# A change to a kernel

A Trainium2 kernel in raw Bass. Each change is traced through the code before it is run; then its result is given, and at the end why.

## The inputs

The reference program's inputs, by name, type and shape:

~~~text
x: float32 [8, 512, 256]
itok_B_0_8: int32 [8]
condB_tauraws: float32 [8]
cond_256: float32 [8, 64]
condB_bn2: float32 [8]
cond_1024: float32 [8, 256]
L0_cond_W1: float32 [10, 256, 64]
L0_cond_b1: float32 [10, 64]
L0_cond_W2: float32 [10, 64, 256]
L0_cond_b2: float32 [10, 256]
L0_cond_gamma: float32 [10, 256]
L0_cond_beta: float32 [10, 256]
L0_ffn_Wg: float32 [8, 256]
L0_ffn_W1: float32 [8, 256, 1024]
L0_ffn_b1: float32 [8, 1024]
L0_ffn_W2: float32 [8, 1024, 256]
L0_ffn_b2: float32 [8, 256]
L1_cond_tau_ctx: float32 []
L1_cond_Wg: float32 [256, 512]
L1_cond_bg: float32 [256]
L1_cond_Wn1: float32 [64, 256]
L1_cond_bn1: float32 [64]
L1_cond_Wsoma: float32 [256, 256]
L1_cond_bsoma: float32 [256]
L1_cond_Wtemp: float32 [256, 256]
L1_cond_btemp: float32 [256]
L1_cond_Wout: float32 [256, 256]
L1_cond_gamma: float32 [256]
L1_cond_beta: float32 [256]
L1_ffn_router_w: float32 [64, 256]
L1_ffn_w_gate: float32 [64, 256, 192]
L1_ffn_w_up: float32 [64, 256, 192]
L1_ffn_w_down: float32 [64, 192, 256]
L1_ffn_ws_gate_up: float32 [256, 384]
L1_ffn_ws_down: float32 [192, 256]
~~~

## The kernel

This version passes the check below. Parts that the changes do not touch are left out, as marked.

~~~python
from contextlib import ExitStack
import concourse.bass as bass
from concourse import mybir
F32 = mybir.dt.float32
F32R = mybir.dt.float32r
BF16 = mybir.dt.bfloat16
I32 = mybir.dt.int32
U32 = mybir.dt.uint32
ALU = mybir.AluOpType
ACT = mybir.ActivationFunctionType
AX = mybir.AxisListType
P = 128
B, S, H = 8, 512, 256
TOK = B * S
CT = H // P
TT = S // P
LANGS, AD = 10, 64
# ... lines 18 to 29 stand in the diff
def level(m, per=1):
    return (m + 1 + CREDIT) * per
def wait_moved(eng, sem, m, per):
    if not isinstance(m, int) or m >= 0:
        eng.wait_ge(sem, (m + 1) * per)
def settle(eng, tally):
    eng.sem_inc(tally, 1)
def build(nc, t):
    ctx = ExitStack()
    credited = []
    def sb(name, shape, dt=F32):
        return ctx.enter_context(nc.sbuf_tensor(name, shape, dt))
    def sem(name, per=1):
        s = ctx.enter_context(nc.semaphore(name))
        if per:
            credited.append((s, per))
        return s
    out = t["out"]
# ... lines 48 to 53 stand in the diff
        ident = sb("ident", [P, P])
# ... lines 55 to 59 left out
        before = sb("before", [NT, NT], BF16)
# ... lines 61 to 70 left out
        wtemp = sb("wtemp", [P, CT, H])
# ... lines 72 to 79 stand in the diff
        ws_db = sb("ws_db", [P, H])
        bg_h = sb("bg_h", [P, CT])
# ... lines 82 to 88 stand in the diff
        alpha = sb("alpha", [P, D + 1])
        blend = sb("blend", [P, CT, D])
        blend_m = sb("blend_m", [P, CT])
# ... lines 92 to 97 stand in the diff
            return ctx_of[0].enter_context(nc.sbuf_tensor(name, shape, dt))
# ... lines 99 to 127 left out
        lists = sb("lists", [P, 2, 2, B * E0])
        first_wins = sb("first_wins", [P, B * E0])
        idx_f = sb("idx_f", [P, B * E0])
# ... lines 131 to 137 stand in the diff
        ex_lo = [sb(f"ex_lo{p}", [P, CT, S], F32R) for p in range(2)]
        h1_raw = [sb(f"h1_raw{p}", [P, S]) for p in range(4)]
        h1_hi = sb("h1_hi", [P, FT0, S], F32R)
        h1_lo = sb("h1_lo", [P, FT0, S], F32R)
# ... lines 142 to 165 stand in the diff
        veps1 = sb("veps1", [P, TT])
# ... lines 167 to 178 left out
        hsB = sb("hsB", [P, S])
# ... lines 180 to 192 left out
        slot_g = sb("slot_g", [P, 4])
# ... lines 194 to 200 stand in the diff
        hrow = [sb(f"hrow{p}", [P, FF1]) for p in range(2)]
        hidT = [sb(f"hidT{p}", [P, 2, P]) for p in range(2)]
        ys = [sb(f"ys{i}", [P, H]) for i in range(4)]
        share = [sb(f"share{i}", [P, 1]) for i in range(4)]
        bank = ctx.enter_context(nc.psum_tensor("bank", [P, 8, 512], F32))
        def two(n):
            return bank[:, n:n + 2, :]
# ... lines 208 to 213 stand in the diff
        LAST = slice(P - FR, P)
        assert FR == P - FR
        loaded0 = sem("loaded0", 0)
        loaded1 = sem("loaded1", 0)
        x1_set = sem("x1_set", 0)
        z_dummy = sem("z_dummy", 0)
        zeros_set = sem("zeros_set", 0)
        ident_set = sem("ident_set", 0)
        consts = sem("consts", 0)
        tally = sem("tally", 0)
        prep1 = sem("prep1", 0)
        prep1a = sem("prep1a", 0)
        N_CONST0 = 2
        a_in = [sem(f"a_in{p}", 16 * 7) for p in range(2)]
        a_stored = [sem(f"a_stored{p}", 16) for p in range(2)]
        a_xTm, a_xT, a_hm, a_h, a_ad, a_y, a_mv, a_rstd, a_nrm, a_nT, a_yT, a_lgm, a_lg = (
            sem("a_" + n) for n in ("xTm", "xT", "hm", "h", "ad", "y", "mv", "rstd", "nrm", "nT", "yT", "lgm", "lg"))
        k_sub, k_exp, k_prob, k_pT, k_sel, k_idx, k_lists, k_rev, k_tab = (
            sem("k_" + n, 0) for n in ("sub", "exp", "prob", "pT", "sel", "idx", "lists", "rev", "tab"))
        b_w1, b_w2 = sem("b_w1", 16), sem("b_w2", 32)
        b_w1h, b_w1l, b_w2h, b_w2l = sem("b_w1h"), sem("b_w1l"), sem("b_w2h"), sem("b_w2l")
        b_hi, b_lo, b_xraw = sem("b_hi"), sem("b_lo"), sem("b_xraw")
        b_got = [sem(f"b_got{p}", 0) for p in range(2)]
        b_put = [sem(f"b_put{p}", 0) for p in range(2)]
# ... lines 238 to 252 stand in the diff
        e_got = [sem(f"e_got{i}", 0) for i in range(4)]
        e_put = [sem(f"e_put{p}", 0) for p in range(2)]
        e_sum = sem("e_sum", 0)
        (e_ms, e_R, e_Rc, e_B, e_S, e_G, e_slot, e_T, e_xT, e_gu, e_sg, e_h, e_hT, e_hc, e_d, e_ys) = (
            sem("e_" + n) for n in ("ms", "R", "Rc", "B", "S", "G", "slot", "T", "xT", "gu", "sg", "h", "hT", "hc", "d", "ys"))
# ... lines 258 to 274 left out
        def ahead(work, b, p, d, front, middle):
            if d < D - 2:
                if middle:
# ... lines 278 to 288 stand in the diff
            step(B // 2 - 1, 1, False, False, True, True, True)
# ... lines 290 to 292 left out
        def _(sp):
            def a_load(h, p):
                b = 2 * h + p
                sp.wait_ge(a_y, level(b - 2))
                settle(sp, tally)
                lang = sp.value_load(t["ids"][0:1, bass.ds(b, 1)], min_val=0, max_val=LANGS - 1)
                sp.dma_start(xt[p][:, :, :], x_rows[bass.ds(b * S, S), :].rearrange("(t p) c -> p t c", p=P)).then_inc(a_in[p], 16)
                sp.dma_start(w1c[p][:, :, :], t["aW1"].rearrange("l (c p) a -> l p c a", p=P)[bass.ds(lang, 1), :, :, :].rearrange("l p c a -> (l p) c a")).then_inc(a_in[p], 16)
# ... lines 301 to 308 left out
            def b_load(g, last):
                for q in range(2):
# ... lines 311 to 313 left out
                    sp.wait_ge(b_w2l, level(e - 1))
                    sp.wait_ge(b_oa, level(2 * (e - 2) + 1))
                    sp.dma_start(w2s[:, :].rearrange("p (f c) -> p f c", c=H), t["fW2"].rearrange("e (f p) c -> e p f c", p=P)[bass.ds(e, 1), :, :, :].rearrange("e p f c -> (e p) f c")).then_inc(b_w2, 16)
                    sp.dma_start(b2r[q][:, :], t["fb2"][bass.ds(e, 1), :].to_broadcast([P, H])).then_inc(b_w2, 16)
            ffn(sp, b_load)
            wait_moved(sp, b_put[0], E0 - 1, 64)
            def c_load(h, p):
                b = 2 * h + p
                sp.wait_ge(c_Tm, level(b - 2))
                sp.dma_start(x1t[p][:, :, :], x1_rows[bass.ds(b * S, S), :].rearrange("(t p) c -> p t c", p=P)).then_inc(c_in[p], 16)
            def e_load(e):
                r = e % RING
# ... lines 326 to 342 stand in the diff
                    sp.wait_ge(c_fin, level(q - 1))
# ... lines 344 to 354 stand in the diff
        def _(pool):
            G = nc.gpsimd
# ... lines 357 to 360 left out
            G.memset(hT[AD:AD + 1, :], 1.0)
            pool.drain()
# ... lines 363 to 375 stand in the diff
            G.iota(iota_f[:, :], [[1, P]], base=0, channel_multiplier=0, allow_small_or_imprecise_dtypes=True)
            pool.drain()
            G.iota(iota_p[:, :], [[0, 1]], base=0, channel_multiplier=1, allow_small_or_imprecise_dtypes=True)
# ... lines 379 to 389 left out
            G.affine_select(out=flip[:, :], in_=flip[:, :], compare_op=ALU.not_equal, fill=1.0, base=1 - P,
                            pattern=[[1, P]], channel_multiplier=1)
            pool.drain()
            pool.drain()
            G.affine_select(out=tri[:, :], in_=tri[:, :], compare_op=ALU.is_ge, fill=0.0, base=0,
                            pattern=[[1, P]], channel_multiplier=-1)
# ... lines 396 to 405 stand in the diff
                pool.wait_ge(a_mv, level(b))
# ... lines 407 to 410 left out
                G.tensor_tensor(rstd[p][:, :], veps[:, :], mhalf[:, :], ALU.pow).then_inc(a_rstd, 1)
# ... lines 412 to 429 left out
            def b_scatter(g, r):
# ... lines 431 to 434 left out
                G.tensor_copy(put[p][:, :], idxT[:, 4 * p:4 * p + 4, bass.ds(e, 1)].rearrange("p b e -> p (b e)")).then_inc(b_place, 1)
                pool.wait_ge(b_place, level(s))
                settle(pool, tally)
                for j in range(4):
                    G.indirect_dma_start(x1_rows[:, :], bass.IndirectOffsetOnAxis(ap=put[p][:, j:j + 1], axis=0),
                                         ob[p][:, j, :], None, compute_op=ALU.add).then_inc(b_put[p], 16)
            def rstd_of(q):
                pool.wait_ge(c_mv, level(q))
                pool.wait_ge(c_no, level(q - 1))
                settle(pool, tally)
# ... lines 445 to 474 stand in the diff
            ffn(pool, b_group)
            def step(h, p, load, front, middle, gate, share):
# ... lines 477 to 490 stand in the diff
            pool.wait_ge(c_zst, level(B - 1, 16))
# ... lines 492 to 497 left out
            def e_scatter(e):
                pool.wait_ge(e_ys, level(e))
                wait_moved(pool, e_put[e % 2], e // 2 - 1, 16)
                G.indirect_dma_start((out, odd_rows)[e % 2][:, :], bass.IndirectOffsetOnAxis(ap=slots[:, e:e + 1], axis=0),
                                     ys[e % 4][:, :], None, compute_op=ALU.add).then_inc(e_put[e % 2], 16)
# ... lines 503 to 516 left out
        def _(act):
            A = nc.scalar
# ... lines 519 to 530 left out
            def a_back(h, p):
# ... lines 532 to 535 left out
                for c in range(CT):
                    o = A.activation(yT[:, c, :], bank[:, 5 + c, :], ACT.Identity,
                                     bias=bet0[:, bass.ds(b, 1), c], scale=gam0[:, bass.ds(b, 1), c])
# ... lines 539 to 567 left out
            for dst, src in (
# ... lines 569 to 579 left out
                    (ws_db[LAST, :], t["wsd"][P:FF1, :]),
                    (bg_h[:, :], t["cbg"]),
# ... lines 582 to 590 stand in the diff
                    (tau[:, D:D + 1], t["tau_ctx"].rearrange("(o d) -> o d", o=1).to_broadcast([P, 1])),
                    (blend[:, :, :], t["blendT"].rearrange("(c p) d -> p c d", p=P))):
                act.dma_start(dst, src).then_inc(loaded1, 16)
                n += 1
            assert n == N_LOADED1
            for first in (True, False):
                src, dst, came, split = ((w1s, w1_hi, b_w1, b_w1h) if first else (w2s, w2_hi, b_w2, b_w2h))
                act.wait_ge(came, level(0, 16 if first else 32))
                for n in range(4):
                    A.activation(dst[0][:, n * 512:(n + 1) * 512], src[:, n * 512:(n + 1) * 512], ACT.Copy).then_inc(split, 1)
            WC = CT * FF0 // 4
            def w_hi(e, q, first, n):
                src, dst, came, split, used = ((w1s, w1_hi, b_w1, b_w1h, b_hm) if first else
# ... lines 604 to 609 left out
            def b_group(g, last):
                for r in range(4):
                    s, e, p, q = 4 * g + r, 2 * g + (r >> 1), r & 1, r >> 1
                    act.wait_ge(b_o, level(s - 1))
                    for f in range(FT0 + 1):
                        if f < FT0:
# ... lines 616 to 618 left out
                            A.activation(h1_raw[f % 4][:, :], bank[:, 2 + f % 4, :], ACT.Gelu_apprx_tanh,
                                         bias=b1_0[:, bass.ds(e, 1), f]).then_inc(b_h, 1)
                        if f:
                            act.wait_ge(b_h, level(8 * s + f - 1))
                            A.activation(h1_hi[:, f - 1, :], h1_raw[(f - 1) % 4][:, :], ACT.Copy).then_inc(b_hi, 1)
# ... lines 624 to 627 left out
            act.wait_ge(prep1a, 1)
# ... lines 629 to 638 stand in the diff
                act.wait_ge(c_gat, level(n - 1))
# ... lines 640 to 669 stand in the diff
                for c in range(CT):
                    o = A.activation(soma[pn][:, c, :], bank[:, 2 + c, :], ACT.Gelu, bias=bsoma[:, c:c + 1])
# ... lines 672 to 680 stand in the diff
                act.wait_ge(c_am, level(q - 1))
                for c in range(CT):
                    o = A.activation(zT[:, c, :], bank[:, c, :], ACT.Identity, bias=bet1[:, c:c + 1],
                                     scale=gam1[:, c:c + 1])
                o.then_inc(c_zT, 1)
            def shared_b_out(q):
                act.wait_ge(c_bm, level(q))
                act.wait_ge(c_hsB, level(q - 1))
                A.activation(sgB[:, :], bank[0:FR, 2, :], ACT.Tanh, scale=0.5).then_inc(c_bt, 1)
            def exponentials(q):
                act.wait_ge(c_neg, level(q))
                act.wait_ge(c_zr, level(q - 1))
                A.activation(ex[:, :, :], neg[:, :, :], ACT.Exp).then_inc(c_ex, 1)
            def shared_out(q):
                act.wait_ge(c_am, level(q))
                A.activation(sgA[:, :], bank[:, 2, :], ACT.Tanh, scale=0.5).then_inc(c_at, 1)
# ... lines 697 to 703 stand in the diff
                        exponentials(b - 2)
                        shared_out(b - 2)
                    if d == 1 and gate:
# ... lines 707 to 717 stand in the diff
                        z_out(b - 1)
# ... lines 719 to 722 left out
            def front_only():
# ... lines 724 to 735 stand in the diff
                act.wait_ge(e_gu, level(e))
                act.wait_ge(e_h, level(e - 2))
                A.activation(sg1[e % 2][:, :], bank[:, 4 + e % 2, 0:FF1], ACT.Silu).then_inc(e_sg, 1)
            def hidden_out(e):
                act.wait_ge(e_hT, level(e))
                act.wait_ge(e_d, level(e - 2))
                A.activation(hidT[e % 2][:, :, :].rearrange("p k c -> p (k c)"), bank[:, 6 + e % 2, 0:2 * P],
                             ACT.Copy).then_inc(e_hc, 1)
            def rows_out(e):
                act.wait_ge(e_d, level(e))
                wait_moved(act, e_put[e % 2], e // 2 - 2, 16)
                A.activation(ys[e % 4][:, :], bank[:, 6 + e % 2, H:2 * H], ACT.Copy).then_inc(e_ys, 1)
# ... lines 748 to 755 left out
        def _(dve):
# ... lines 757 to 878 left out
            def b_group(g, last):
                for r in range(4):
# ... lines 881 to 883 left out
                    for f in range(FT0):
                        dve.wait_ge(b_hi, level(8 * s + f))
                        V.tensor_tensor(h1_lo[:, f, :], h1_raw[f % 4][:, :], h1_hi[:, f, :].bitcast(F32),
                                        ALU.subtract).then_inc(b_lo, 1)
# ... lines 888 to 894 left out
            dve.wait_ge(loaded1, 16 * N_LOADED1)
# ... lines 896 to 906 stand in the diff
            V.tensor_scalar(alpha[:, :], alpha[:, :], 1.0, None, ALU.add)
            V.tensor_reduce(blend_s[:, :], blend[:, :, :], AX.X, ALU.add)
# ... lines 909 to 914 left out
            V.tensor_tensor(blend[:, :, :], blend[:, :, :], blend_s[:, :].unsqueeze(2).to_broadcast([P, CT, D]), ALU.mult)
# ... lines 916 to 936 stand in the diff
                for c in range(CT):
                    o = V.tensor_tensor_scan(ctxT[:, c, :], held[:, D:D + 1].to_broadcast([P, S]), x1T[:, c, :],
                                             0.0, ALU.mult, ALU.add)
# ... lines 940 to 953 stand in the diff
                for j in range(TT):
                    V.bn_stats(stat1[:, j, :], rows4(0)[:, j, :])
# ... lines 956 to 1044 left out
            def last_share():
# ... lines 1046 to 1060 left out
                prep(1, 3)
# ... lines 1062 to 1071 stand in the diff
                    return
# ... lines 1073 to 1083 stand in the diff
                        pick(b - 2)
# ... lines 1085 to 1134 left out
        def _(pe):
            T = nc.tensor
# ... lines 1137 to 1212 left out
            def b_group(g, last):
                for r in range(4):
# ... lines 1215 to 1230 left out
                    pe.wait_ge(b_oa, level(s - 1))
                    for j in range(4):
# ... lines 1233 to 1239 left out
                        if j == TT - 1:
# ... lines 1241 to 1251 stand in the diff
                    for c in range(k):
                        o = T.matmul(bank[:, o_banks + n, :], w[:, c, n * P:(n + 1) * P], src[c], start=(c == 0),
                                     stop=(c == k - 1))
                return o
# ... lines 1256 to 1282 stand in the diff
                    pe.wait_ge(c_hsA, level(n - 3))
                for c, src in enumerate((x1T[:, 0, :], x1T[:, 1, :], ctxT[:, 0, :], ctxT[:, 1, :])):
                    o = T.matmul(bank[:, 2 + half, :], wg1[:, c, half * P:(half + 1) * P], src, start=(c == 0),
                                 stop=(c == 2 * CT - 1))
# ... lines 1287 to 1293 stand in the diff
                pe.wait_ge(c_top, level(q - 1))
# ... lines 1295 to 1326 left out
                o.then_inc(c_am, 1)
# ... lines 1328 to 1340 stand in the diff
                    pe.wait_ge(e_ms, level(k))
# ... lines 1342 to 1345 left out
                elif part == 1:
                    pe.wait_ge(e_Rc, level(k))
                    settle(pe, tally)
                    T.matmul(bank[0:NT, prep_bank(k) + 1, 508:512], before[:, :], Rx[:, :, P - 1], start=True, stop=True).then_inc(e_B, 1)
# ... lines 1350 to 1362 left out
            def step(h, p, load, front, middle, gate, share):
                b = 2 * h + p
                if isinstance(b, int) and b == B + 1:
# ... lines 1366 to 1372 stand in the diff
                        shared_a_in(b - 2)
                    if d == 1 and gate:
# ... lines 1375 to 1407 left out
            b_T_in(0, 0, 0)
# ... lines 1409 to 1416 stand in the diff
            def rows_in(e):
# ... lines 1418 to 1423 left out
            def gate_up(e):
                wait_moved(pe, e_w[e % RING], e // RING, 32)
# ... lines 1426 to 1431 left out
            def hidden_in(e):
                pe.wait_ge(e_h, level(e))
                pe.wait_ge(e_ys, level(e - 2))
                T.transpose(bank[:, 6 + e % 2, 0:P], hrow[e % 2][:, 0:P], ident[:, :])
# ... lines 1436 to 1441 stand in the diff
                    m = T.matmul(o, hidT[e % 2][:, n, :], w[:, at:at + H], start=(n == 0), stop=(n == 1))
# ... lines 1443 to 1445 left out
            for e in range(E1 + 2):
# ... lines 1447 to 1453 left out
                if e >= 2:
# ... lines 1455 to 1461 stand in the diff
    ("aW1", "L0_cond_W1", ""), ("ab1", "L0_cond_b1", ""), ("aW2", "L0_cond_W2", ""),
# ... lines 1463 to 1472 left out
def kernel(**inputs):
# ... lines 1474 to 1478 left out
    gate, up = (np.asarray(inputs[name]).reshape(E1, CT, P, FF1).swapaxes(1, 2) for name in ("L1_ffn_w_gate", "L1_ffn_w_up"))
# ... lines 1480 to 1499 left out
~~~

## The check

Each version is built for the chip and then run in the instruction-level simulator with its race detector on. The run must end, and the outputs must be finite and agree with the reference within bounds. A version can fail by a data race, a semaphore race, a deadlock, NaN or inf, wrong values, a read of memory that it has not written, or a refusal by the build. The simulator fills memory that was never written with NaN and refuses most reads of bytes that still belong to an earlier tile.

## Change 1, to the kernel above

~~~diff
--- before.py
+++ after.py
@@ -18,12 +18,13 @@
 E0, K0, FF0 = 8, 128, 1024
 FT0 = FF0 // P
 D = 8
-MR = 2 * 32 + D
+HD = D // 2
+DRIVES, TRACES = 3, 3
 HN = H // 4
 E1, TOPK, CAP, FF1 = 64, 8, 128, 192
 NT = TOK // P
 ZW = H + E1
-RING = 8
+RING = 11
 WW = CT * 2 * FF1 + 2 * H
 EPS = 1e-5
 CREDIT = 12
@@ -48,6 +49,7 @@
     x_rows = t["x"].rearrange("b s h -> (b s) h")
     n0_rows = nc.dram_tensor("n0_rows", (TOK, H), F32, kind="Internal").ap()
     x1_rows = nc.dram_tensor("x1_rows", (TOK, H), F32, kind="Internal").ap()
+    m_rows = nc.dram_tensor("m_rows", (2, D * S), F32, kind="Internal").ap()
     odd_rows = nc.dram_tensor("odd_rows", (TOK + P, H), F32, kind="Internal").ap()
     z_rows = nc.dram_tensor("z_rows", (TOK + P, ZW), F32, kind="Internal").ap()
     with ctx:
@@ -72,8 +74,6 @@
         wout = sb("wout", [P, CT, H])
         wn1 = sb("wn1", [P, CT, HN])
         wn2 = sb("wn2", [HN, D])
-        wn2_3 = sb("wn2_3", [HN, MR])
-        spread = sb("spread", [MR, D, P], BF16)
         router = sb("router", [P, CT, E1])
         ws_gu = sb("ws_gu", [P, CT, 2 * FF1])
         ws_da = sb("ws_da", [P, H])
@@ -82,7 +82,7 @@
         btemp_h = sb("btemp_h", [P, CT])
         bsoma = sb("bsoma", [P, CT])
         bn1 = sb("bn1", [HN, 1])
-        bn2_h = sb("bn2_h", [MR, 1])
+        bn2_h = sb("bn2_h", [D, 1])
         gam1 = sb("gam1", [P, CT])
         bet1 = sb("bet1", [P, CT])
         tau = sb("tau", [P, D + 1])
@@ -92,6 +92,7 @@
         blend_s = sb("blend_s", [P, CT])
         mask_all = sb("mask_all", [P, E1, NT], BF16)
         Rx = sb("Rx", [NT, 4, P + 3], BF16)
+        put = [sb(f"put{p}", [P, 4], I32) for p in range(2)]
         layer0 = ExitStack()
         outer, ctx_of = ctx, [layer0]
         def sb(name, shape, dt=F32):
@@ -131,7 +132,6 @@
         adapter.close()
         ctx_of[0] = layer0
         take = [sb(f"take{p}", [P, 4], I32) for p in range(2)]
-        put = [sb(f"put{p}", [P, 4], I32) for p in range(2)]
         xg0 = [sb(f"xg0_{p}", [P, 4, H]) for p in range(2)]
         ex_raw = sb("ex_raw", [P, CT, S])
         ex_hi = [sb(f"ex_hi{p}", [P, CT, S], F32R) for p in range(2)]
@@ -142,24 +142,23 @@
         ob = [sb(f"ob{p}", [P, 4, H]) for p in range(2)]
         layer0.close()
         ctx_of[0] = outer
-        x1t = [sb(f"x1t{p}", [P, TT, H]) for p in range(2)]
-        x1T = sb("x1T", [P, CT, S])
-        ctxT = sb("ctxT", [P, CT, S])
-        wgt = sb("wgt", [P, CT, S])
-        gated2 = [sb(f"gated2_{p}", [P, CT, S]) for p in range(2)]
+        SLOT = CT * S
+        head = sb("head", [P, 4 * SLOT])
+        x1t = [head[:, p * SLOT:(p + 1) * SLOT].rearrange("p (t h) -> p t h", t=TT) for p in range(2)]
+        x1T, ctxT = (head[:, n * SLOT:(n + 1) * SLOT].rearrange("p (c s) -> p c s", c=CT) for n in (2, 3))
+        gated_0 = sb("gated_0", [P, CT, S])
         h1T = sb("h1T", [HN, S])
-        t8 = sb("t8", [MR, S])
-        m8 = sb("m8", [MR, S])
-        rest = sb("rest", [MR, S])
-        parts = [sb(f"parts{p}", [MR, S], BF16) for p in range(2)]
+        t8 = sb("t8", [D, S])
+        m8 = sb("m8", [D, S])
         soma = [sb(f"soma{p}", [P, CT, S]) for p in range(2)]
-        md = [sb(f"md{p}", [P, S]) for p in range(2)]
-        drives = sb("drives", [P, 6 * CT * S])
-        drive, trace = (
-            [drives[:, n * CT * S:(n + 1) * CT * S].rearrange("p (c s) -> p c s", c=CT) for n in span]
-            for span in (range(4), range(4, 6)))
+        md_0 = sb("md_0", [P, HD, S])
+        gb_0 = sb("gb_0", [P, CT, S])
+        body = sb("body", [P, (4 + DRIVES + TRACES) * SLOT])
+        md = [md_0[:, :, :], body[:, 0:2 * SLOT].rearrange("p (d s) -> p d s", d=HD)]
+        parts = [body[:, n * SLOT:(n + 1) * SLOT].rearrange("p (c s) -> p c s", c=CT) for n in range(2, 4 + DRIVES + TRACES)]
+        gated2, gb = [gated_0[:, :, :], parts[0]], [gb_0[:, :, :], parts[1]]
+        drive, trace = parts[2:2 + DRIVES], parts[2 + DRIVES:]
         acc = [sb(f"acc{p}", [P, CT, S]) for p in range(2)]
-        gt = sb("gt", [P, CT, S])
         prodT = sb("prodT", [P, CT, S])
         stat1 = sb("stat1", [P, TT, 6])
         mv1 = sb("mv_b", [P, TT, 2])
@@ -194,7 +193,9 @@
         slots = sb("slots", [P, E1], I32)
         xg1 = [sb(f"xg1_{i}", [P, ZW]) for i in range(4)]
         xgT = [sb(f"xgT{i}", [P, CT, P]) for i in range(4)]
-        wring = [sb(f"wring{i}", [P, WW]) for i in range(4)] + [drives[:, i * WW:(i + 1) * WW] for i in range(RING - 4)]
+        HEADS = 4 * SLOT // WW
+        wring = [(head[:, i * WW:(i + 1) * WW] if i < HEADS else body[:, (i - HEADS) * WW:(i - HEADS + 1) * WW])
+                 for i in range(RING)]
         wex = [w[:, 0:CT * 2 * FF1 + H] for w in wring]
         wdb = [w[:, CT * 2 * FF1 + H:WW] for w in wring]
         sg1 = [sb(f"sg1_{p}", [P, FF1]) for p in range(2)]
@@ -208,6 +209,8 @@
         def rows4(n):
             return bank[:, n:n + 2, :].rearrange("p k (j c) -> p (k j) c", c=H)
         decay = bank[:, 7, 0:D + 1]
+        def h1_bank(n):
+            return 6 if n else 4
         def prep_bank(k):
             return 6 if isinstance(k, int) and k < 2 else 1
         FR = FF1 - P
@@ -238,15 +241,17 @@
         b_take, b_place = sem("b_take"), sem("b_place")
         b_T, b_exT, b_hm, b_h, b_o, b_oa, b_out = (
             sem("b_" + n) for n in ("T", "exT", "hm", "h", "o", "oa", "out"))
-        c_r1, c_r2, c_sp2 = sem("c_r1"), sem("c_r2"), sem("c_sp2")
-        c_m8, c_t8, c_sp, c_cut, c_scan = (sem("c_" + n) for n in ("m8", "t8", "sp", "cut", "scan"))
+        c_m8, c_t8, c_mod, c_gb, c_scan, c_add = (sem("c_" + n) for n in ("m8", "t8", "mod", "gb", "scan", "add"))
+        c_mst = sem("c_mst", 16)
+        c_mdl = [sem(f"c_mdl{n}", 16) for n in range(2)]
+        c_pad, e_pad = sem("c_pad", 0), sem("e_pad", 0)
         c_in = [sem(f"c_in{p}", 16) for p in range(2)]
         c_xr, c_zst, c_ost = sem("c_xr", 16), sem("c_zst", 16), sem("c_ost", 16)
-        (c_Tm, c_x1T, c_ctx, c_wgm, c_wgt, c_gat, c_h1m, c_h1, c_som, c_so, c_mm, c_md, c_u, c_acc,
+        (c_Tm, c_x1T, c_ctx, c_wgm, c_wgt, c_gat, c_h1m, c_h1, c_som, c_so, c_u,
          c_tem, c_gt, c_pr, c_om, c_mv, c_rs, c_no, c_zm, c_zT, c_lgm, c_neg, c_ex, c_top, c_zr,
          c_bm, c_bt, c_hsB, c_am, c_at, c_hsA, c_dm, c_fin) = (
             sem("c_" + n) for n in (
-                "Tm", "x1T", "ctx", "wgm", "wgt", "gat", "h1m", "h1", "som", "so", "mm", "md", "u", "acc",
+                "Tm", "x1T", "ctx", "wgm", "wgt", "gat", "h1m", "h1", "som", "so", "u",
                 "tem", "gt", "pr", "om", "mv", "rs", "no", "zm", "zT", "lgm", "neg", "ex", "top", "zr",
                 "bm", "bt", "hsB", "am", "at", "hsA", "dm", "fin"))
         e_w = [sem(f"e_w{i}", 0) for i in range(RING)]
@@ -278,11 +283,13 @@
                     work(b, p, d + 2)
             elif front:
                 work(b + 1, 1 - p, d + 2 - D)
+        def added(b, d):
+            return level((D - 1) * b + d - 1)
         def conditioning(eng, first, step):
             first()
             step(0, 0, True, True, True, False, False)
             step(0, 1, True, True, True, True, False)
-            with eng.Fori(1, B // 2 - 1) as i:
+            for i in range(1, B // 2 - 1):
                 step(i, 0, True, True, True, True, True)
                 step(i, 1, True, True, True, True, True)
             step(B // 2 - 1, 0, False, True, True, True, True)
@@ -326,17 +333,27 @@
                 sp.wait_ge(e_d, level(e - RING))
                 sp.dma_start(wex[r], t["mwp"][e, :, :]).then_inc(e_w[r], 16)
                 sp.dma_start(wdb[r][LAST, :], t["mwd"][e, :, :]).then_inc(e_w[r], 16)
+            def m_load(b, n):
+                sp.wait_ge(c_mst, level(b, 16))
+                sp.wait_ge(c_u, level(D * (b - 1) + n * HD + HD - 1))
+                if b == 0 and n == 1:
+                    sp.wait_ge(b_oa, level(2 * E0 - 1))
+                sp.dma_start(md[n].rearrange("p d s -> p (d s)"), m_rows[b % 2:b % 2 + 1, n * HD * S:(n + 1) * HD * S].to_broadcast([P, HD * S])).then_inc(c_mdl[n], 16)
             def c_first():
                 c_load(0, 0)
                 c_load(0, 1)
+                m_load(0, 0)
+                m_load(0, 1)
             def c_step(h, p, load, front, middle, gate, share):
                 b = 2 * h + p
                 if load:
                     c_load(h + 1, p)
-                if isinstance(b, int) and b == 1:
+                if b == 1:
                     wait_moved(sp, b_put[1], E0 - 1, 64)
-                if isinstance(b, int) and b == B:
-                    for e in range(4):
+                if b == B - 1:
+                    sp.wait_ge(c_som, level(B - 1))
+                    sp.wait_ge(c_gat, level(B - 1))
+                    for e in range(HEADS):
                         e_load(e)
                 if share:
                     q = b - 2
@@ -344,11 +361,19 @@
                     sp.dma_start(xr[:, :, :], x1_rows[bass.ds(q * S, S), :].rearrange("(t p) c -> p t c", p=P)).then_inc(c_xr, 16)
                     sp.wait_ge(c_zr, level(q))
                     sp.dma_start(z_rows[bass.ds(q * S, S), :].rearrange("(t p) c -> p t c", p=P), zrow[:, :, :]).then_inc(c_zst, 16)
+                if front:
+                    m_load(b + 1, 0)
+                if share:
                     sp.wait_ge(c_fin, level(q))
                     sp.dma_start(out[bass.ds(q * S, S), :].rearrange("(t p) c -> p t c", p=P), ost[:, :, :]).then_inc(c_ost, 16)
+                if front:
+                    m_load(b + 1, 1)
+                if b == B:
+                    sp.wait_ge(c_add, added(B - 1, D - 1))
+                    for e in range(HEADS, RING):
+                        e_load(e)
             conditioning(sp, c_first, c_step)
-            sp.wait_ge(c_acc, level(B - 1))
-            for e in range(4, E1):
+            for e in range(RING, E1):
                 e_load(e)
             sp.wait_ge(e_sum, 16)
         @block.gpsimd
@@ -363,13 +388,11 @@
             G.affine_select(out=ident[:, :], in_=ident[:, :], compare_op=ALU.not_equal, fill=1.0, base=0,
                             pattern=[[-1, P]], channel_multiplier=1)
             pool.drain().then_inc(ident_set, 1)
-            G.memset(bn2_h[:, :], 0.0)
+            G.memset(ws_db[0:P - FR, :], 0.0)
             pool.drain()
             G.memset(tri[:, :], 1.0)
             pool.drain()
             G.memset(before[:, :], 1.0)
-            pool.drain()
-            G.memset(spread[:, :, :], 0.0)
             pool.drain()
             G.memset(mhalf[:, :], -0.5)
             pool.drain()
@@ -396,10 +419,6 @@
             pool.drain()
             G.affine_select(out=before[:, :], in_=before[:, :], compare_op=ALU.is_ge, fill=0.0, base=-1,
                             pattern=[[1, NT]], channel_multiplier=-1)
-            for part in range(3):
-                pool.drain()
-                G.affine_select(out=spread[:, :, :], in_=spread[:, :, :], compare_op=ALU.not_equal, fill=1.0,
-                                base=-32 * part, pattern=[[-1, D], [0, P]], channel_multiplier=1)
             pool.drain().then_inc(consts, 1)
             def a_pow(h, p):
                 b = 2 * h + p
@@ -445,30 +464,24 @@
                 G.tensor_scalar(veps1[:, :], mv1[:, :, 1], 4 * EPS, None, ALU.add)
                 pool.drain()
                 G.tensor_tensor(rstd1[:, :], veps1[:, :], mhalf[:, :], ALU.pow).then_inc(c_rs, 1)
-            def first_rest(n, pn):
-                pool.wait_ge(c_sp, level(n))
-                G.tensor_tensor(rest[:, :], m8[:, :], parts[pn][:, :], ALU.subtract).then_inc(c_r1, 1)
-            def second_rest(n, pn):
-                pool.wait_ge(c_sp2, level(n))
-                settle(pool, tally)
+            def drive_of(b, p, d):
+                n = D * b + d
+                if d % HD == 0:
+                    pool.wait_ge(c_mdl[d // HD], level(b, 16))
+                pool.wait_ge(c_gb, level(n))
+                pool.wait_ge(c_scan, level(n - DRIVES))
+                G.tensor_tensor(drive[n % DRIVES], gb[d % 2],
+                                md[d // HD][:, d % HD, :].unsqueeze(1).to_broadcast([P, CT, S]), ALU.mult).then_inc(c_u, 1)
+            def add_trace(b, p, d):
+                pool.wait_ge(c_scan, level(D * b + d))
                 pool.drain()
-                G.tensor_tensor(rest[64:MR, :], rest[64:MR, :], parts[pn][64:MR, :], ALU.subtract).then_inc(c_r2, 1)
-                pool.drain()
-            def drive_of(b, p, d):
-                pool.wait_ge(c_md, level(D * b + d))
-                pool.wait_ge(c_gat, level(b))
-                pool.wait_ge(c_scan, level(D * b + d - 4))
-                G.tensor_tensor(drive[d % 4][:, :, :], gated2[p][:, :, :],
-                                md[d % 2][:, :].unsqueeze(1).to_broadcast([P, CT, S]), ALU.mult).then_inc(c_u, 1)
+                G.tensor_tensor(acc[p][:, :, :], acc[p][:, :, :], trace[((D - 1) * b + d - 1) % TRACES], ALU.add).then_inc(c_add, 1)
             def b_group(g, last):
                 for r in range(4):
                     if r < 2:
                         b_gather(g, r + 2)
                     elif not last:
                         b_gather(g + 1, r - 2)
-                    if last and r == 3:
-                        first_rest(0, 0)
-                        second_rest(0, 0)
                     b_scatter(g, r)
             b_gather(0, 0)
             b_gather(0, 1)
@@ -477,14 +490,20 @@
                 b = 2 * h + p
                 for d in range(D):
                     ahead(drive_of, b, p, d, front, middle)
-                    if d == 2 and front:
-                        first_rest(b + 1, 1 - p)
-                    if d == 3 and front:
-                        second_rest(b + 1, 1 - p)
+                    if d == 0 and gate:
+                        add_trace(b - 1, 1 - p, D - 1)
+                    if d > 1 and middle:
+                        add_trace(b, p, d - 1)
+                    if d == 1 and b == B:
+                        pool.wait_ge(c_som, level(B - 1))
+                        for r in range(RING):
+                            o = G.memset(wdb[r][0:P - FR, :], 0.0)
+                        o.then_inc(e_pad, 1)
                     if d == 4 and gate:
                         rstd_of(b - 1)
             def front_only():
                 drive_of(0, 0, 0)
+                G.memset(hsB[0:P - FR, :], 0.0).then_inc(c_pad, 1)
                 drive_of(0, 0, 1)
             conditioning(pool, front_only, step)
             pool.wait_ge(z_dummy, 16 * 6)
@@ -582,9 +601,7 @@
                     (btemp_h[:, :], t["cbtemp"]),
                     (bsoma[:, :], t["cbsoma"]),
                     (bn1[:, :], t["cbn1"].rearrange("(a o) -> a o", o=1)),
-                    (bn2_h[0:D, :], t["cbn2"].rearrange("(d o) -> d o", o=1)),
-                    (bn2_h[32:32 + D, :], t["cbn2"].rearrange("(d o) -> d o", o=1)),
-                    (bn2_h[64:64 + D, :], t["cbn2"].rearrange("(d o) -> d o", o=1)),
+                    (bn2_h[:, :], t["cbn2"].rearrange("(d o) -> d o", o=1)),
                     (gam1[:, :], t["cgam"]),
                     (bet1[:, :], t["cbet"]),
                     (tau[:, 0:D], t["tau"].rearrange("(o d) -> o d", o=1).to_broadcast([P, D])),
@@ -629,10 +646,14 @@
             A.activation(alpha[:, :], tau[:, :], ACT.Exp)
             A.activation(blend[:, :, :], blend[:, :, :], ACT.Exp)
             act.drain().then_inc(prep1, 1)
-            def mod(b, p, d):
-                act.wait_ge(c_mm, level(D * b + d))
+            def weighted(b, p, d):
+                if b == 0 and d == 0:
+                    act.wait_ge(b_oa, level(2 * E0 - 1))
+                act.wait_ge(c_gat, level(b))
                 act.wait_ge(c_u, level(D * b + d - 2))
-                A.activation(md[d % 2][:, :], bank[:, 6, :], ACT.Copy).then_inc(c_md, 1)
+                for c in range(CT):
+                    o = A.activation(gb[d % 2][:, c, :], gated2[p][:, c, :], ACT.Copy, scale=blend[:, c, d:d + 1])
+                o.then_inc(c_gb, 1)
             def x1T_out(n):
                 act.wait_ge(c_Tm, level(n))
                 act.wait_ge(c_som, level(n - 1))
@@ -640,30 +661,22 @@
                 A.activation(x1T[:, :, :], two(4), ACT.Copy).then_inc(c_x1T, 1)
             def wg_out(n):
                 act.wait_ge(c_wgm, level(n))
-                act.wait_ge(c_gat, level(n - 1))
-                for c in range(CT):
-                    o = A.activation(wgt[:, c, :], bank[:, 2 + c, :], ACT.Tanh, bias=bg_h[:, c:c + 1], scale=0.5)
+                for c in range(CT):
+                    o = A.activation(bank[:, 2 + c, :], bank[:, 2 + c, :], ACT.Tanh, bias=bg_h[:, c:c + 1], scale=0.5)
                 o.then_inc(c_wgt, 1)
             def h1_out(n):
                 act.wait_ge(c_h1m, level(n))
                 act.wait_ge(c_m8, level(n - 1))
-                A.activation(h1T[:, :], bank[0:HN, 4, :], ACT.Gelu, bias=bn1[:, :]).then_inc(c_h1, 1)
+                A.activation(h1T[:, :], bank[0:HN, h1_bank(n), :], ACT.Gelu, bias=bn1[:, :]).then_inc(c_h1, 1)
             def t8_out(n, pn):
                 act.wait_ge(c_m8, level(n))
-                act.wait_ge(c_cut, level(n - 1))
-                A.activation(t8[:, :], bank[0:MR, 4, :], ACT.Tanh, bias=bn2_h[:, :], scale=0.5).then_inc(c_t8, 1)
+                A.activation(t8[:, :], bank[0:D, h1_bank(n), :], ACT.Tanh, bias=bn2_h[:, :], scale=0.5).then_inc(c_t8, 1)
                 act.drain()
-                A.activation(m8[:, :], t8[:, :], ACT.Copy, bias=2.0)
-                act.drain()
-                act.wait_ge(c_mm, level(D * (n - 2) + D - 1))
-                A.activation(parts[pn][:, :], m8[:, :], ACT.Copy).then_inc(c_sp, 1)
-            def second_part(n, pn):
-                act.wait_ge(c_r1, level(n))
-                A.activation(parts[pn][32:64, :], rest[32:64, :], ACT.Copy)
-                A.activation(parts[pn][64:MR, :], rest[64:MR, :], ACT.Copy).then_inc(c_sp2, 1)
-            def third_part(n, pn):
-                act.wait_ge(c_r2, level(n))
-                A.activation(parts[pn][64:MR, :], rest[64:MR, :], ACT.Copy).then_inc(c_cut, 1)
+                act.wait_ge(c_mst, level(n - 1, 16))
+                A.activation(m8[:, :], t8[:, :], ACT.Copy, bias=2.0).then_inc(c_mod, 1)
+                act.wait_ge(c_mdl[1], level(n - 2, 16))
+                act.wait_ge(c_mod, level(n))
+                act.dma_start(m_rows[pn:pn + 1, :].rearrange("o (d s) -> (o d) s", d=D), m8[:, :]).then_inc(c_mst, 16)
             def soma_out(n, pn):
                 act.wait_ge(c_som, level(n))
                 act.wait_ge(c_pr, level(n - 2))
@@ -672,9 +685,8 @@
                 o.then_inc(c_so, 1)
             def gate_out(q):
                 act.wait_ge(c_tem, level(q))
-                act.wait_ge(c_pr, level(q - 1))
-                for c in range(CT):
-                    o = A.activation(gt[:, c, :], bank[:, 4 + c, :], ACT.Tanh, bias=btemp_h[:, c:c + 1], scale=0.5)
+                for c in range(CT):
+                    o = A.activation(bank[:, 4 + c, :], bank[:, 4 + c, :], ACT.Tanh, bias=btemp_h[:, c:c + 1], scale=0.5)
                 o.then_inc(c_gt, 1)
             def z_out(q):
                 act.wait_ge(c_zm, level(q))
@@ -697,7 +709,7 @@
             def step(h, p, load, front, middle, gate, share):
                 b = 2 * h + p
                 for d in range(D):
-                    ahead(mod, b, p, d, front, middle)
+                    ahead(weighted, b, p, d, front, middle)
                     if d == 0 and front:
                         h1_out(b + 1)
                     if d == 1 and share:
@@ -707,11 +719,8 @@
                         gate_out(b - 1)
                     if d == 2 and front:
                         t8_out(b + 1, 1 - p)
-                    if d == 3 and front:
-                        second_part(b + 1, 1 - p)
                     if d == 4 and front:
                         wg_out(b + 1)
-                        third_part(b + 1, 1 - p)
                     if d == 6 and front:
                         soma_out(b + 1, 1 - p)
                     if d == 6 and gate:
@@ -724,12 +733,10 @@
                 x1T_out(0)
                 h1_out(0)
                 t8_out(0, 0)
-                second_part(0, 0)
                 wg_out(0)
-                third_part(0, 0)
                 soma_out(0, 0)
-                mod(0, 0, 0)
-                mod(0, 0, 1)
+                weighted(0, 0, 0)
+                weighted(0, 0, 1)
                 x1T_out(1)
             conditioning(act, front_only, step)
             def silu(e):
@@ -896,11 +903,8 @@
             V.tensor_scalar(bg_h[:, :], bg_h[:, :], 0.5, None, ALU.mult)
             V.tensor_scalar(btemp_h[:, :], btemp_h[:, :], 0.5, None, ALU.mult)
             V.tensor_scalar(bn2_h[:, :], bn2_h[:, :], 0.5, None, ALU.mult)
-            V.memset(wn2_3[:, :], 0.0)
             V.tensor_reduce(blend_m[:, :], blend[:, :, :], AX.X, ALU.max)
             dve.drain()
-            for part in range(3):
-                V.tensor_copy(wn2_3[:, 32 * part:32 * part + D], wn2[:, :])
             V.tensor_tensor(blend[:, :, :], blend[:, :, :], blend_m[:, :].unsqueeze(2).to_broadcast([P, CT, D]), ALU.subtract)
             dve.drain().then_inc(prep1a, 1)
             dve.wait_ge(prep1, 1)
@@ -916,21 +920,17 @@
             dve.drain().then_inc(prep1a, 1)
             def scan_unit(b, p, d):
                 dve.wait_ge(c_u, level(D * b + d))
-                for c in range(CT):
-                    o = V.tensor_tensor_scan(trace[d % 2][:, c, :], decay[:, d:d + 1].to_broadcast([P, S]),
-                                             drive[d % 4][:, c, :], 0.0, ALU.mult, ALU.add)
-                o.then_inc(c_scan, 1)
-            def sum_unit(b, p, d):
                 if d == 0:
                     dve.wait_ge(c_tem, level(b - 2))
-                for c in range(CT):
-                    if d == 0:
-                        o = V.tensor_scalar(acc[p][:, c, :], trace[0][:, c, :], blend[:, c, 0:1], None, ALU.mult)
-                    else:
-                        o = V.scalar_tensor_tensor(acc[p][:, c, :], trace[d % 2][:, c, :], blend[:, c, d:d + 1],
-                                                   acc[p][:, c, :], ALU.mult, ALU.add)
-                if d == D - 1:
-                    o.then_inc(c_acc, 1)
+                    dst = acc[p]
+                else:
+                    n = (D - 1) * b + d - 1
+                    dve.wait_ge(c_add, level(n - TRACES))
+                    dst = trace[n % TRACES]
+                for c in range(CT):
+                    o = V.tensor_tensor_scan(dst[:, c, :], decay[:, d:d + 1].to_broadcast([P, S]),
+                                             drive[(D * b + d) % DRIVES][:, c, :], 0.0, ALU.mult, ALU.add)
+                o.then_inc(c_scan, 1)
             def ctx_scan(n, held=decay):
                 dve.wait_ge(c_x1T, level(n))
                 dve.wait_ge(c_wgm, level(n - 1))
@@ -940,14 +940,14 @@
                 o.then_inc(c_ctx, 1)
             def gate_in(n, pn):
                 dve.wait_ge(c_wgt, level(n))
-                dve.wait_ge(c_u, level(D * (n - 2) + D - 1))
-                V.scalar_tensor_tensor(gated2[pn][:, :, :], wgt[:, :, :], 1.0, x1T[:, :, :], ALU.add,
+                dve.wait_ge(c_gb, level(D * (n - 2) + D - 1))
+                V.scalar_tensor_tensor(gated2[pn], two(2), 1.0, x1T, ALU.add,
                                        ALU.mult).then_inc(c_gat, 1)
             def gate_soma(q, pq):
                 dve.wait_ge(c_gt, level(q))
                 dve.wait_ge(c_so, level(q))
                 dve.wait_ge(c_om, level(q - 1))
-                V.scalar_tensor_tensor(prodT[:, :, :], gt[:, :, :], 1.0, soma[pq][:, :, :], ALU.add,
+                V.scalar_tensor_tensor(prodT[:, :, :], two(4), 1.0, soma[pq][:, :, :], ALU.add,
                                        ALU.mult).then_inc(c_pr, 1)
             def stats(q):
                 dve.wait_ge(c_om, level(q))
@@ -1062,10 +1062,6 @@
                 dve.drain()
             def step(h, p, load, front, middle, gate, share):
                 b = 2 * h + p
-                if isinstance(b, int) and b == B:
-                    dve.drain()
-                    for r in range(RING):
-                        V.memset(wdb[r][0:P - FR, :], 0.0)
                 if isinstance(b, int) and b == B + 1:
                     dve.drain()
                     last_share()
@@ -1073,11 +1069,6 @@
                 for d in range(D):
                     if middle:
                         scan_unit(b, p, d)
-                    if d == 0 and gate:
-                        sum_unit(b - 1, 1 - p, D - 1)
-                    if d and middle:
-                        sum_unit(b, p, d - 1)
-                    dve.drain()
                     if d == 0 and front:
                         ctx_scan(b + 1)
                     if d == 0 and share:
@@ -1241,11 +1232,6 @@
                             o.then_inc(b_o, 1)
                         if last and r == 3:
                             row_0(j)
-            def mod(b, p, d):
-                if d == 0:
-                    pe.wait_ge(c_cut, level(b))
-                pe.wait_ge(c_md, level(D * b + d - 1))
-                T.matmul(bank[:, 6, :], spread[:, d, :], parts[p][:, :], start=True, stop=True).then_inc(c_mm, 1)
             def project(o_banks, w, src):
                 for n in range(CT):
                     k = len(src)
@@ -1256,27 +1242,28 @@
             def x1T_in(n, hn, pn):
                 pe.wait_ge(c_in[pn], level(hn, 16))
                 pe.wait_ge(c_fin, level(n - 4))
-                pe.wait_ge(c_t8, level(n - 1))
-                pe.wait_ge(c_gt, level(n - 3))
+                if n == 1:
+                    pe.wait_ge(c_t8, level(0))
+                pe.wait_ge(c_pr, level(n - 3))
                 for c in range(CT):
                     for j in range(TT):
                         o = T.transpose(bank[:, 4 + c, j * P:(j + 1) * P], x1t[pn][:, j, c * P:(c + 1) * P], ident[:, :])
                 o.then_inc(c_Tm, 1)
             def h1_in(n):
                 pe.wait_ge(c_x1T, level(n))
-                for c in range(CT):
-                    o = T.matmul(bank[0:HN, 4, :], wn1[:, c, :], x1T[:, c, :], start=(c == 0), stop=(c == CT - 1))
+                pe.wait_ge(c_t8, level(n - 1))
+                for c in range(CT):
+                    o = T.matmul(bank[0:HN, h1_bank(n), :], wn1[:, c, :], x1T[:, c, :], start=(c == 0), stop=(c == CT - 1))
                 o.then_inc(c_h1m, 1)
             def temp_in(q, pq, front):
-                pe.wait_ge(c_acc, level(q))
+                pe.wait_ge(c_add, added(q, D - 1))
                 if front:
-                    pe.wait_ge(c_h1, level(q + 2))
+                    pe.wait_ge(c_x1T, level(q + 2))
                 pe.wait_ge(c_fin, level(q - 2))
                 project(4, wtemp, [acc[pq][:, 0, :], acc[pq][:, 1, :]]).then_inc(c_tem, 1)
             def t8_in(n):
                 pe.wait_ge(c_h1, level(n))
-                pe.wait_ge(c_gt, level(n - 2))
-                T.matmul(bank[0:MR, 4, :], wn2_3[:, :], h1T[:, :], start=True, stop=True).then_inc(c_m8, 1)
+                T.matmul(bank[0:D, h1_bank(n), :], wn2[:, :], h1T[:, :], start=True, stop=True).then_inc(c_m8, 1)
             def wg_in(n, half):
                 if half == 0:
                     pe.wait_ge(c_ctx, level(n))
@@ -1287,7 +1274,7 @@
                 if half == 1:
                     o.then_inc(c_wgm, 1)
             def soma_in(n):
-                pe.wait_ge(c_wgt, level(n))
+                pe.wait_ge(c_gat, level(n))
                 project(2, wsoma, [x1T[:, 0, :], x1T[:, 1, :]]).then_inc(c_som, 1)
             def out_in(q):
                 pe.wait_ge(c_pr, level(q))
@@ -1328,13 +1315,13 @@
             def down_in(q, gate, front):
                 pe.wait_ge(c_hsA, level(q))
                 if gate:
-                    pe.wait_ge(c_gt, level(q + 1))
-                if front:
-                    pe.wait_ge(c_t8, level(q + 3))
+                    pe.wait_ge(c_pr, level(q + 1))
+                if q == 0:
+                    pe.wait_ge(c_pad, 1)
                 pe.wait_ge(c_fin, level(q - 1))
                 for j in range(TT):
                     T.matmul(rows4(4)[:, j, :], hsA[:, j * P:(j + 1) * P], ws_da[:, :], start=True, stop=False)
-                    o = T.matmul(rows4(4)[:, j, :], hsB[LAST, j * P:(j + 1) * P], ws_db[LAST, :], start=False, stop=True)
+                    o = T.matmul(rows4(4)[:, j, :], hsB[:, j * P:(j + 1) * P], ws_db[:, :], start=False, stop=True)
                 o.then_inc(c_dm, 1)
             def prep(k, part):
                 if part == 0:
@@ -1366,7 +1353,6 @@
                     last_share()
                     return
                 for d in range(D):
-                    ahead(mod, b, p, d, front, middle)
                     if d == 0 and front:
                         h1_in(b + 1)
                     if d == 1 and share:
@@ -1409,8 +1395,6 @@
             ffn(pe, b_group)
             def front_only():
                 pe.wait_ge(b_oa, level(2 * E0 - 1))
-                mod(0, 0, 0)
-                mod(0, 0, 1)
                 x1T_in(1, 0, 1)
             conditioning(pe, front_only, step)
             pe.wait_ge(c_fin, level(B - 1))
@@ -1436,6 +1420,8 @@
                 T.transpose(bank[:, 6 + e % 2, P:2 * P], hrow[e % 2][:, FR:FF1], ident[:, :]).then_inc(e_hT, 1)
             def down(e):
                 pe.wait_ge(e_hc, level(e))
+                if e == 0:
+                    pe.wait_ge(e_pad, 1)
                 w, o = wring[e % RING], bank[:, 6 + e % 2, H:2 * H]
                 for n in range(2):
                     at = CT * 2 * FF1 + n * H
@@ -1455,7 +1441,7 @@
                     down(e - 2)
                 if k + 2 < E1 // 4 and i < 3:
                     prep(k + 2, i)
-N_LOADED1 = 24
+N_LOADED1 = 22
 LAYOUT = [
     ("x", "x", ""), ("ids", "itok_B_0_8", ""), ("tau", "condB_tauraws", ""),
     ("cWn2T", "cond_256", "transposed"), ("cbn2", "condB_bn2", ""), ("blendT", "cond_1024", "transposed"),
~~~

### Trace

1. Hunks in order.
- Constants: `HD`=4, `DRIVES, TRACES = 3, 3`, `RING` 8 to 11; `MR` goes.
- DRAM `m_rows` [2, 4096] is added.
- `wn2_3` and `spread` go; `bn2_h` becomes [8,1]; `put` moves outside `layer0`.
- `head`, `body`, `md_0`, `gb_0`, `gated_0` replace separate tiles; `wgt`, `gt`, `rest` and the bf16 `parts` go.
- `wring` becomes views of `head` and `body`; `h1_bank` uses bank 4, then 6.
- Semaphores `c_mod`, `c_gb`, `c_add`, `c_mst`, `c_mdl`, `c_pad`, `e_pad` are new. `Fori` becomes a Python loop.
- SP: `m_load`, earlier `e_load`. Pool: `drive_of`, `add_trace`, zero pads. ACT: `weighted`, in-place PSUM tanh, `m_rows` store. DVE: `scan_unit` without `sum_unit` or the per-`d` drain. PE: no `mod`, new bank waits, full-height `hsB` matmul. `N_LOADED1` = 22.

2. Sizes. `SLOT` = 2*512 = 1024 floats and `WW` = 768+512 = 1280. `head` is 4096 floats, so `HEADS` = 3 (3840 used). `body` is 10*1024 = 10240 = 8*1280, and 3+8 = 11 = `RING`. `md[1]` takes slots 0-1, `gated2[1]` 2, `gb[1]` 3, `drive` 4-6, `trace` 7-9. These do not overlap. The old tiles here, with `wring`, took about 86 KiB and the new ones take 72 KiB, so no new space pressure arises. Two bias loads leave the list: 24-2 = 22.

3. Are negative levels still covered? `CREDIT` is 12. The lowest new arguments are `e - RING` = -11, which gives 2, and `D * (n - 2) + D - 1` = -9, which gives 4. `m_load` at b=0, n=0 has -5, giving 8. All are met by the credit.

4. Modulation path. ACT writes `m8` after `act.wait_ge(c_mst, level(n - 1, 16))`, increments `c_mod`, waits for it, and stores row `pn`. SP loads after `sp.wait_ge(c_mst, level(b, 16))`. The row parity agrees: `1 - p` equals (b+1)%2. Can store n overwrite row n-2 under a load? `c_mdl[1]` for n-2 is waited on. For half 0, the load increments another semaphore, `c_mdl[0]`, which ACT does not wait for here. For n=2 in step 1, however, ACT has already passed `c_u` waits for units of batch 1, and the pool met `c_mdl[0]` for batch 0 before those units. Half 0 is therefore closed by `pool.wait_ge(c_mdl[d // HD], level(b, 16))`.

5. Are `md` overwrites ordered? `m_load(b, n)` waits for `c_u` at 8(b-1)+4n+3, the last unit using that half. The same chain keeps only one load per `c_mdl` semaphore in flight.

6. Unit ring. At b=1, d=0: n=8, `drive[2]`, and `c_scan` is awaited through unit 5, whose slot was also 2. The scan reads `(D * b + d) % DRIVES` = 2. `gb[d % 2]` waits for `c_u` two units back. Trace index 7b+d-1 waits for `c_add` three back. Adds run d=1..6 at pool d=2..7, then d=7 at the next step's d=0: seven per batch, matching `added`. The d=0 scan writes `acc` directly, after `c_tem` of b-2. The pool drains before each dependent add. Blend is now applied before a linear scan, so the value is the same up to rounding.

7. Can this chain deadlock? In step b the pool at d=6 needs `c_mdl[0]` of b+1. SP gets there after `c_zr(b-2)`, which DVE produces in step b. By then drive (b,7) has been issued at pool d=5 and adds through d=4 are done, so the d=7 scan can run. `rstd_of(b-1)` has gone at d=4. `m_load(b+1, 1)` follows `c_fin(b-2)` and is first needed at the next step's d=2. ACT's `c_mst` and `c_mdl[1]` waits in step b at d=2 refer to older batches. No cycle shows.

8. Banks 2 and 3. ACT writes tanh in place in fp32 after `c_wgm`, and DVE reads `two(2)` with `x1T` in SBUF, so only one tensor input is in PSUM. PE's next printed writer, `soma_in`, now waits for `c_gat`. `x1T_out` also waits for `c_gat` of n-1, so the later read of `x1T` is covered.

9. Banks 4 and 5. After in-place `gate_out`, DVE reads `two(4)` until `c_pr`. `x1T_in` at n=b+2 waits for `c_pr(b-1)`, and `down_in` waits for `c_pr(q + 1)`, the same batch. The dropped `c_t8` wait could expose `x1T_out(n-1)`, but PE's own `h1_in` waits for `c_x1T` earlier in the step. `temp_in` waits for `c_x1T(q + 2)`. For n=1, which follows h1 in bank 4, the `c_t8` wait stays.

10. Bank 6 has lost `mod`. `h1_in` waits for `c_t8(n-1)` and `t8_in` for `c_h1`. `prep_bank` 6 serves only after the last batch's h1. `decay` in bank 7 is separate from the h1 bank.

11. Expert ring over old buffers. SP fills `head` after `c_som(7)` and `c_gat(7)`: transposes, ctx, wg and soma reads are all finished. It fills `body` after the last `c_add`, which implies every scan, drive and `gb` read. The pool memsets at b=8, d=1 follow its own last add, plus `c_som`. They cover partitions 0-63 of `wdb`, while DMAs write `wdb[r][LAST, :]` and the other columns, so the two are disjoint. `down` waits for `e_pad` at e=0, and later loads never touch the zeros.

12. Zero halves of the shared matmul. `ws_db[0:64]` is memset and `LAST` is loaded. `hsB[0:64]` is memset before `c_pad`, which `down_in` awaits at q=0. Zeros times zeros add nothing, and no NaN remains.

13. Overlay with layer 0. `weighted(0,0)` and `m_load(0,1)` wait for the last `b_oa`; drives follow through `c_gb`. `m_load(0,0)` does not wait for it, and `md_0` sits about 34-42 KiB into the outer area, where early `parts` and `soma` used to sit. The layer-0 tiles under it are in left-out lines, so this stays a residual risk. `put` outside `layer0` protects indices of scatters in flight.

14. New operands. ACT `Copy` with `scale=blend[:, c, d:d + 1]` is a per-partition pointer, which the Trainium skill's ScalarE page allows. DVE finishes `blend` before `gate_in`, so `c_gat` publishes it. Pool instructions use SBUF only.

15. The removed `dve.drain()` per `d` separated hidden DVE functions too. Their own waits are not printed, so no fault can be shown. The printed chains it served, scan to sum, now cross to Pool with semaphores.

16. Weighing. No certain fault was met. The riskiest new access is the reuse of `body` by `e_load(3..10)`, closed by `sp.wait_ge(c_add, added(B - 1, D - 1))`. The leftover doubts are the early `md_0` overlay and the removed drain, both of which would show as a data race. The forecast is a pass.

Verdict before the run: it passes the check (chance of passing: 73 in 100).

### Result

The version failed with a data race.

~~~text
RaceCondition: Single-core race (core 0)
WRITE(body) without proper synchronization with prior op READ(body) which is Pool instruction #333, but this WRITE is only synchronized with Pool instructions through #332.
Prior Instruction I-1636 :  PL TensorTensor out=[dt.float32@acc1_set:[[1024, 128], [1, 1024]]] in=[dt.float32@acc1_set:[[1024, 128], [1, 1024]], dt.float32@body_set+8192:[[10240, 128], [1, 1024]]] op=AluOpType.add  update:S[c_add]++1
Current Instruction I-1647 :  PL Memset out=[dt.float32@body_set+8704:[[10240, 64], [1, 256]]] mode=Const constant=0 
~~~

## Trying a fix

The message sets two Pool instructions against each other. I-1636, Pool instruction #333, is the last `add_trace`: index 7*7+7-1 = 55, and 55 % 3 = 1, so `trace[1]` is slot 8, elements 8192 to 9215 of `body`. I-1647 is the memset of `wdb[9]`, which starts at 6*1280+1024 = 8704, inside that slot. The drain in `add_trace` stands before the add and covers only instructions through #332. The new memset loop at `d == 1 and b == B` waits for `c_som`, which says nothing of this add; issue order alone is no completion. A repair must complete the add before the first memset. A drain before the loop does so for all eleven slots. The SP refill of `body` already waits for `c_add`.

~~~diff
--- before.py
+++ after.py
@@ -497,4 +497,5 @@
                     if d == 1 and b == B:
                         pool.wait_ge(c_som, level(B - 1))
+                        pool.drain()
                         for r in range(RING):
                             o = G.memset(wdb[r][0:P - FR, :], 0.0)
~~~

The drain completes the last add before any zero is written, just as the existing drain covered everything through #332. Scan accesses are closed by `c_scan`, and accesses of `head` by `c_som`. No count or space changes, and the drain waits only for Pool's own earlier work, so it adds no cycle. What remains is the expert phase after this point, which the stop may have hidden: the refilled ring, `e_pad`, and the values. Chance of passing: 85 in 100.

The patched version passed the check.

The run confirms that the drain before the loop orders the last trace add ahead of the zero pads, and that no second fault lay behind it in the simulator; the patched version was not run on a chip. The patch cures the fault and keeps the whole change. It gives up only the freedom of the first memsets to start while earlier Pool work is unfinished. The try asked for more than the rule does: of the memsets only that of `wdb[9]` meets the slot of the last add, so the add has to be complete before that one and not before the first. A wait for `c_add` at `added(B - 1, D - 1)` on Pool, in the place of the drain, would order the pair as well.

## Why change 1 failed

The deciding rule is the message's: a Pool write needs synchronization with an earlier Pool read of the same bytes, and neither issue order nor the wait for `c_som`, which is not ordered after the add, supplies it. Before the change DVE did both the sums and the memsets, and a `dve.drain()` stood directly before the memset loop.

On a chip the pair looks harmless. Both operands start at partition 0, so each Q7 core keeps its own 16 partitions, and the GPSIMD page says a core starts the next instruction after finishing its share. Not run on a chip.

The trace in hindsight. Step 11 went wrong: "The pool memsets at b=8, d=1 follow its own last add, plus `c_som`." It took issue order on Pool for completion. It also tested the memsets only against the DMAs' partitions, not against the add that had just read the same slot. Printed code showed the gap: `add_trace` ends with `.then_inc(c_add, 1)`, which Pool does not await before the memset loop.

Step 1 noted the zero pads on Pool, but no step asked what became of the drain that had stood before them on DVE. Step 15 considered only the per-`d` drain.

Step 16 weighed the wrong access as the riskiest: `added(B - 1, D - 1)` does close the reuse of `body` by SP's loads, but it does not order Pool's own memsets, which the step left out. Its leftover doubts, the `md_0` overlay and the removed per-`d` drain, also stand in the patched version, which reported no fault for them; that settles nothing about the chip.

To carry over. When a memset over reused memory moves to another engine, compute its byte range against that engine's last access and find a drain or completion wait after that access. A drain placed before that access does not cover it, nor does another engine's semaphore whose increment is not ordered after the access.
